# A change to a kernel

A Trainium2 kernel in raw Bass. Each change is traced through the code before it is run; then its result is given, and at the end why.

## The inputs

From the reference program:

~~~python
kernel_name = 'mk_adaln_d1_jaxref_r8_e971c3'
~~~

The reference program's inputs, by name, type and shape:

~~~text
L0_attn_x: float32 [1, 2048, 256]
L0_attn_w_qa: float32 [256, 96]
L0_attn_q_a_norm_w: float32 [96]
L0_attn_w_qb: float32 [96, 3072]
L0_attn_w_kva: float32 [256, 128]
L0_attn_kv_a_norm_w: float32 [64]
L0_attn_w_kvb: float32 [64, 4096]
L0_attn_w_o: float32 [2048, 256]
L0_ffn_w_gate: float32 [256, 8]
L0_ffn_wi_0: float32 [8, 256, 128]
L0_ffn_wi_1: float32 [8, 256, 128]
L0_ffn_wo: float32 [8, 128, 256]
L0_c: float32 [1, 256]
L0_wmod: float32 [256, 1536]
~~~

## The kernel

This version passes the check below. Parts that the changes do not touch are left out, as marked.

~~~python
import itertools
import math
from contextlib import ExitStack
import numpy as np
import concourse.bass as bass
import concourse.mybir as mybir
F32 = mybir.dt.float32
F32R = mybir.dt.float32r
BF16 = mybir.dt.bfloat16
F16 = mybir.dt.float16
U32 = mybir.dt.uint32
ACT = mybir.ActivationFunctionType
ALU = mybir.AluOpType
AXX = mybir.AxisListType.X
P = 128
S, D = 2048, 256
H, QL, KVL = 16, 96, 64
DN, DR, DV = 128, 64, 128
E, M = 8, 128
NT = S // P
NP = H // 2
KD = D // P
BT = 4
NB = NT // BT
BW = BT * P
SCALE = 1.0 / math.sqrt(DN + DR)
LN_EPS, RMS_EPS = 1e-5, 1e-6
# ... lines 28 to 34 stand in the diff
FIRST_UNIT = []
for _k, (_, _g, _) in enumerate(ITEMS):
    FIRST_UNIT.append(len(UNITS))
    UNITS += [(_k, 2 * _n, None) for _n in range(2 * _g)] + [(_k, BT * _g, 0), (_k, BT * _g + 2, 2)]
NU = len(UNITS)
FIRST_UNIT.append(NU)
CHUNKS = [(_k, _t, _c, BT if _c < _g else _t + 1) for _k, (_, _g, _) in enumerate(ITEMS) for _t in range(BT) for _c in range(_g + 1)]
NC = len(CHUNKS)
FIRST_CHUNK = [2 * u for u in FIRST_UNIT]
PT_RING, SHIFTS, Q_SLOTS, MAXIMA = 4, 4, 3, 4
AHEAD, PREP_AHEAD = 5, 6
# ... lines 46 to 52 stand in the diff
    PREP_ROUND[_p] = min([CHUNK_ROUND[FIRST_CHUNK[2 * _p]] - PREP_AHEAD] + [r - 4 for r in PREP_ROUND[_p + 1:_p + 2]])
ROUNDS = range(PREP_ROUND[0], NU + 2)
CHUNKS_AT = {r: [] for r in ROUNDS}
for _c, _r in enumerate(CHUNK_ROUND):
    CHUNKS_AT[_r].append(_c)
SHIFT_AT = {r: i for i, r in enumerate(SHIFT_ROUND)}
PREP_AT = {r + n: (p, n) for p, r in enumerate(PREP_ROUND) for n in range(4)}
ITEM_MAX_AT = {FIRST_UNIT[i] - AHEAD: i for i in range(NI)}
# ... lines 61 to 67 stand in the diff
def seen_by(n):
    use = WORK_ORDER[n]
    return {"max": "v", "shift": "a", "q": "va"}[use[0]] if use[0] != "q" or use[2] < 2 else ""
SEEN = {e: [0, *itertools.accumulate(e in seen_by(n) for n in range(len(WORK_ORDER)))] for e in "av"}
def live(u, half):
    d = UNITS[u][2]
    return 0 if d is None else (d + half) * P
def seed_on_vector(u):
    return UNITS[u][2] == 2
OPS = [0, *itertools.accumulate(1 if d is None else 2 for _, _, d in UNITS)]
SEEDS = {e: [0, *itertools.accumulate(seed_on_vector(u) == (e == "v") for u in range(NU))] for e in "av"}
ENDS = [0, *itertools.accumulate(d is not None for _, _, d in UNITS)]
def adaln_block_kernel(nc, x, w_qa, q_norm, w_qb, w_kva, kv_norm, w_kvb, w_o, w_gate, wi_0, wi_1, wo, c, wmod,
                       cos_t, sin_t, cos_k, sin_k, out):
    stack = ExitStack()
    def sb(scope, name, shape, dt=F32):
        return scope.enter_context(nc.sbuf_tensor(name, shape, dt))
    def sem(name):
        return stack.enter_context(nc.semaphore(name))
    with stack:
        pair0, pair1 = (stack.enter_context(nc.psum_tensor(f"pair{n}", [P, 2, BW], F32)) for n in range(2))
        bank = [pair[:, half, :] for pair in (pair0, pair1) for half in range(2)]
        bank += [stack.enter_context(nc.psum_tensor(f"bank{n}", [P, BW], F32)) for n in range(4, 8)]
        lat = sb(stack, "lat", [P, NT, H * KVL])
        w_vo = sb(stack, "w_vo", [P, NP, D])
        rowsum = sb(stack, "rowsum", [P, NT, H])
        ident = sb(stack, "ident", [P, P])
        gates = sb(stack, "gates", [P, 2, D])
# ... lines 96 to 108 left out
        wq_dram = nc.dram_tensor("wq_parts", (2, NP, QL, 3 * P), F32, kind="Internal").ap()
# ... lines 110 to 113 left out
def prepare(nc, sb, sem, k):
    bank, lat, ident, modc, gates, neg_half = k["bank"], k["lat"], k["ident"], k["modc"], k["gates"], k["neg_half"]
# ... lines 116 to 118 left out
    with ExitStack() as own:
# ... lines 120 to 135 left out
        wq_hi = sb(own, "wq_hi", [QL, NP, 3 * P], F32R)
        wq_lo = sb(own, "wq_lo", [QL, NP, 3 * P], F32R)
# ... lines 138 to 187 left out
        with nc.Block() as block:
            @block.sync
            def _(sp):
                sp.dma_start(wqb, k["w_qb"].rearrange("p (h n) -> p h n", h=H)).then_inc(ld_qb, 16)
                for kd in range(KD):
                    sp.dma_start(ccol[:, kd:kd + 1], k["c"][0, kd * P:kd * P + P].rearrange("(p a) -> p a", a=1)).then_inc(ld_c, 16)
                sp.dma_start(qnw[:, :], k["q_norm"].rearrange("(p a) -> p a", a=1)).then_inc(ld_qb, 16)
                sp.dma_start(wm, k["wmod"].rearrange("(k p) n -> p k n", p=P)).then_inc(ld_mod, 16)
                sp.dma_start(wa[:, :, 0:QL], k["w_qa"].rearrange("(k p) n -> p k n", p=P)).then_inc(ld_a, 16)
                sp.dma_start(wa[:, :, QL:], k["w_kva"].rearrange("(k p) n -> p k n", p=P)).then_inc(ld_a, 16)
                sp.dma_start(wov, k["w_o"].rearrange("(h p) n -> p h n", p=P)).then_inc(ld_o, 16)
                sp.wait_ge(wqh_ok, 4 + len(moves))
                sp.wait_ge(wql_ok, 4 + len(moves))
                for part, w in enumerate((wq_hi, wq_lo)):
                    raw = w[:, :, :].bitcast(F32)
                    sp.dma_start(wq_dram[part, 0:NP].rearrange("g p n -> p g n"), raw).then_inc(wq_out, 16)
                sp.wait_ge(wq_out, 32)
            @block.gpsimd
            def _(pool):
                pool.memset(ident[:, :], 0.0).then_inc(consts, 1)
                pool.memset(ident16[:, :], 0.0).then_inc(consts, 1)
                pool.memset(mask16[:, :], 0.0).then_inc(consts, 1)
                pool.memset(neg_half[:, :], -0.5).then_inc(consts, 1)
                pool.memset(values[:, :, 2 * KVL:], 1.0).then_inc(consts, 1)
                pool.wait_ge(consts, 5)
                for m in (ident, ident16):
                    pool.affine_select(out=m[:, :], in_=m[:, :], compare_op=ALU.not_equal, fill=1.0, base=0,
                                       pattern=[[-1, P]], channel_multiplier=1).then_inc(consts, 1)
                pool.affine_select(out=mask16[:, :], in_=mask16[:, :], compare_op=ALU.is_ge, fill=MASKED, base=0,
# ... lines 217 to 223 stand in the diff
                                       op=ALU.pow).then_inc(rms_ok, 1)
                    pool.wait_ge(kk_v, b * 12 + 12)
                    pool.tensor_tensor(out=kk[:, :, KVL:KVL + DR], in0=kk[:, :, KVL:KVL + DR], in1=krot[:, :, :],
                                       op=ALU.add).then_inc(kk_ok, 1)
                    pool.wait_ge(kk_a, b * (3 * BT) + 3 * BT)
                    vb = values[:, bass.ds(b * BT, BT), :]
                    pool.tensor_copy(vb[:, :, KVL:2 * KVL], kk[:, :, 0:KVL]).then_inc(vh_ok, 1)
                    pool.wait_ge(vh_ok, b + 1)
                    pool.tensor_tensor(out=vb[:, :, 0:KVL], in0=kk[:, :, 0:KVL], in1=vb[:, :, KVL:2 * KVL],
                                       op=ALU.subtract).then_inc(vl_ok, 1)
            @block.scalar
            def _(act):
                act.dma_start(kvnw[:, :], k["kv_norm"].rearrange("(p a) -> p a", a=1)).then_inc(ld_kvb, 16)
                act.dma_start(wkvb, k["w_kvb"].rearrange("p (h n) -> p h n", h=H)).then_inc(ld_kvb, 16)
                act.dma_start(xs[:, :, :], k["x"].rearrange("a (t p) d -> p (a t) d", p=P)).then_inc(ld_x, 16)
                act.dma_start(ck[:, :, :], k["cos_k"].rearrange("(t p) n -> p t n", p=P)).then_inc(ld_rope, 16)
                act.dma_start(sk[:, :, :], k["sin_k"].rearrange("(t p) n -> p t n", p=P)).then_inc(ld_rope, 16)
                act.wait_ge(ld_c, 16 * KD)
                act.activation(csilu[:, :], ccol[:, :], ACT.Silu).then_inc(silu_c, 1)
                for n, (kind, g) in enumerate(groups):
                    if n % 2 == 0:
                        act.wait_ge(wt_mm, n + 1)
# ... lines 246 to 257 left out
                    for kd in range(KD):
                        act.wait_ge(xt_mm, b * KD + kd + 1)
                        act.activation(ht[:, kd, :], bank[kd][:, :], ACT.Identity, scale=modc[:, 1, kd:kd + 1],
                                       bias=modc[:, 0, kd:kd + 1]).then_inc(ht_ok, 1)
                def turn(b, last):
                    for t in range(BT):
                        act.wait_ge(a_mm, b * BT + t + 1)
                        of = bank[2 + t][:, :]
                        for n, (a, w) in enumerate(((0, QL), (QL, KVL))):
                            act.activation(junk[:, t, a:a + w], of[:, a:a + w], ACT.Square, scale=1.0 / math.sqrt(w),
                                           accum_out=ms[:, t, n:n + 1]).then_inc(ms_ok, 1)
                    act.wait_ge(rms_ok, b + 1)
                    for t in range(BT):
                        of = bank[2 + t][:, :]
                        act.wait_ge(kk_v, b * (3 * BT) + 3 * t + 3)
                        act.activation(qn[:, t, :], of[:, 0:QL], ACT.Copy, scale=rms[:, t, 0:1]).then_inc(kk_a, 1)
                        for at in (0, KVL + DR):
                            act.activation(kk[:, t, at:at + KVL], of[:, QL:QL + KVL], ACT.Copy,
                                           scale=rms[:, t, 1:2]).then_inc(kk_a, 1)
                    if not last:
                        normed(b + 1)
                    for n, (hi, _) in enumerate(kt):
# ... lines 280 to 286 stand in the diff
            def _(dve):
                dve.sem_inc(lo_ok, 3)
                dve.wait_ge(ld_kvb, 32)
                dve.tensor_scalar(wkvb, wkvb, kvnw[:, :], None, ALU.mult).then_inc(wscaled, 1)
                dve.wait_ge(ld_qb, 32)
                dve.tensor_scalar(wqb, wqb, qnw[:, :], SCALE, ALU.mult, ALU.mult).then_inc(wscaled, 1)
                dve.wait_ge(silu_c, 1)
                for kd in range(KD):
                    dve.tensor_copy(crep[:, kd, :], csilu[:, kd:kd + 1].to_broadcast([P, P])).then_inc(crep_ok, 1)
                for n, (kind, g) in enumerate(groups):
                    if n % 2 == 1:
                        dve.wait_ge(wt_mm, n + 1)
                        to, of = group_out(kind, g)
                        dve.tensor_copy(to, of).then_inc(wt_v, 1)
                dve.wait_ge(ld_x, 16)
                for t in range(NT):
                    dve.bn_stats(stats[:, t, :], xs[:, t, :]).then_inc(st_ok, 1)
                dve.wait_ge(st_ok, NT)
                for t in range(NT):
                    dve.bn_aggr(mv[:, t, :], stats[:, t, :]).then_inc(mv_ok, 1)
                dve.wait_ge(mv_ok, NT)
                dve.tensor_scalar(rstd[:, :], mv[:, :, 1], LN_EPS, None, ALU.add).then_inc(var_ok, 1)
# ... lines 309 to 337 left out
                for n in range(NP // 2):
# ... lines 339 to 345 left out
                                          mv[:, bass.ds(b * BT + t, 1), 0:1].rearrange("p a n -> p (a n)"),
                                          rstd[:, bass.ds(b * BT + t, 1)], ALU.subtract, ALU.mult).then_inc(xn_ok, 1)
                def turn(b, last):
                    if not last:
                        dve.wait_ge(xt_mm, b * KD + KD)
                        dve.memset(turnstile[:, :], 0.0)
                        normalise(b + 1)
                    dve.wait_ge(ms_ok, b * 2 * BT + 2 * BT)
                    dve.tensor_scalar(rms[:, :, :], ms[:, :, :], RMS_EPS, None, ALU.add).then_inc(mse_ok, 1)
                    for t in range(BT):
                        rope = bank[2 + t][:, QL + KVL:QL + KVL + DR]
                        ckt = ck[:, bass.ds(b * BT + t, 1), :].rearrange("p a n -> p (a n)")
                        skt = sk[:, bass.ds(b * BT + t, 1), :].rearrange("p a n -> p (a n)").rearrange("p (i e) -> p i e", e=2)
                        dve.tensor_tensor(out=kk[:, t, KVL:KVL + DR], in0=rope, in1=ckt, op=ALU.mult).then_inc(kk_v, 1)
                        swapped = rope.rearrange("p (i e) -> p i e", e=2)
                        to = krot[:, t, :].rearrange("p (i e) -> p i e", e=2)
                        for e in range(2):
                            dve.tensor_tensor(out=to[:, :, e], in0=swapped[:, :, 1 - e], in1=skt[:, :, e],
                                              op=ALU.mult).then_inc(kk_v, 1)
                    for n, (hi, lo) in enumerate(kt):
                        dve.wait_ge(hi_ok, b * 3 + n + 1)
                        dve.tensor_tensor(out=block_of(lo, n, b), in0=product_of(n), in1=block_of(hi, n, b).bitcast(F32),
# ... lines 368 to 374 stand in the diff
            def _(pe):
                pe.wait_ge(consts, 8)
                pe.wait_ge(wscaled, 1)
                for kind, g in groups:
                    n, step, rows, of = {"q": (g, 4, QL, wqb), "k": (4 + g, 8, KVL, wkvb), "v": (6 + g, 8, KVL, wkvb)}[kind]
                    at = DN if kind == "v" else 0
                    if kind == "q":
                        pe.wait_ge(wscaled, 2)
                    for j in range(step):
                        last = pe.transpose(bank[n][:, j * (BW // step):j * (BW // step) + rows],
                                            of[:, step * g + j, at:at + P], ident[0:rows, 0:rows])
                    last.then_inc(wt_mm, 1)
                pe.wait_ge(wt_a, 4)
                pe.wait_ge(wt_v, 4)
                for g in range(2):
                    for j in range(8):
                        last = pe.matmul(bank[g][0:QL, j * KVL:j * KVL + KVL], wqb_t[:, 8 * g + j, :], wk_t[:, 8 * g + j, :],
                                         start=True, stop=True)
                    last.then_inc(abs_mm, 1)
                pe.wait_ge(ld_mod, 16)
                pe.wait_ge(silu_c, 1)
                for j, part in enumerate((0, 1, 3, 4)):
# ... lines 397 to 409 left out
                for n in range(NP // 2):
# ... lines 411 to 416 left out
                pe.wait_ge(vo_ok, NP // 2)
# ... lines 418 to 420 left out
                    for kd in range(KD):
                        for t in range(BT):
                            last = pe.transpose(bank[kd][:, t * P:t * P + P], xn[:, t, kd * P:kd * P + P], ident[:, :])
                        last.then_inc(xt_mm, 1)
                def turn(b, last_turn):
                    pe.wait_ge(ht_ok, b * KD + KD)
                    for t in range(BT):
                        for kd in range(KD):
                            last = pe.matmul(bank[2 + t][:, 0:QL + KVL + DR], ht[:, kd, t * P:t * P + P], wa[:, kd, :],
                                             start=(kd == 0), stop=(kd == KD - 1))
                        last.then_inc(a_mm, 1)
                    if not last_turn:
                        flip(b + 1)
                    pe.wait_ge(kk_ok, b + 1)
                    pe.wait_ge(kk_a, b * (3 * BT) + 3 * BT)
                    for n, at in enumerate((0, KVL)):
                        pe.wait_ge(lo_ok, b * 3 + 3)
                        for t in range(BT):
                            last = pe.transpose(bank[6 + n][:, t * P:t * P + P], kk[:, t, at:at + P], ident[:, :])
                        last.then_inc(kk_mm, 1)
                    pe.wait_ge(lo_ok, b * 3 + (3 + 1))
                    for t in range(BT):
# ... lines 443 to 449 stand in the diff
    bank, lat, rowsum, ident, wq_dram, values = k["bank"], k["lat"], k["rowsum"], k["ident"], k["wq_dram"], k["values"]
    ident16, mask16 = k["ident16"], k["mask16"]
    kt_hi, kt_lo = (k["kt_a_hi"], k["kt_b_hi"]), (k["kt_a_lo"], k["kt_b_lo"])
    ql = (k["ql_hi"], k["ql_lo"])
    s_pair = [k["pair0"], k["pair1"]]
    o_bank, work_bank = bank[4:6], bank[6:8]
    with ExitStack() as own:
        wq = [sb(own, f"wq_pair_{p}", [QL, 3 * P], F32R) for p in ("hi", "lo")]
        turn_by = sb(own, "turn_by", [P, 2, 2, BW])
        q_hi = sb(own, "q_hi", [P, Q_SLOTS, 2, BW], F32R)
        q_lo = sb(own, "q_lo", [P, Q_SLOTS, 2, BW], F32R)
        qf = sb(own, "qf", [P, 2, BW])
        pt = sb(own, "pt", [P, PT_RING, 2, BW])
        pt_lo = sb(own, "pt_lo", [P, PT_RING, 2, BW], F16)
        shift = sb(own, "shift", [P, SHIFTS, BW])
        mx = k["gates"][:, 0, 0:MAXIMA * BT * NG].rearrange("p (m t g) -> p m t g", t=BT, g=NG)
        nmx = sb(own, "nmx", [P, 2, BT])
        spread = sb(own, "spread", [P, 2, BT, P], F32R)
        ones_r = sb(own, "ones_r", [P, P], F32R)
        wq_in = sem("wq_in")
        turn_in = [sem(f"turn_in_{n}") for n in range(2)]
        q_sum = sem("q_sum")
# ... lines 472 to 476 left out
        work_done = sem("work_done")
        work_seen = {e: sem(f"work_seen_{e}") for e in "av"}
        item_max = sem("item_max")
# ... lines 480 to 486 left out
        def wait_seen(eng, n):
            use = WORK_ORDER[n]
# ... lines 489 to 495 left out
        with nc.Block() as block:
            @block.sync
            def _(sp):
                weights_of = None
                weights_in = 0
                for p, (hp, g) in enumerate(PAIRS):
                    if hp != weights_of:
                        weights_of, weights_in = hp, weights_in + 1
                        if p > 0:
                            sp.wait_ge(work_done, WORK[("q", p - 1, 2)] + 1)
                        for part in range(2):
                            sp.dma_start(wq[part][:, :].bitcast(F32), wq_dram[part, hp]).then_inc(wq_in, 16)
                    if p > 1:
                        sp.wait_ge(q_sum, 2 * p - 2)
                    for n, name in enumerate(("cos_t", "sin_t")):
                        of = k[name].rearrange("d (j g p) -> d j g p", j=BT, g=NG)[:, :, g, :]
                        for half in range(2):
                            sp.dma_start(turn_by[half * DR:half * DR + DR, p % 2, n, :].rearrange("d (j p) -> d j p", j=BT),
                                         of).then_inc(turn_in[p % 2], 16)
                sp.wait_ge(wq_in, 32 * weights_in)
                for n in range(2):
                    sp.wait_ge(turn_in[n], 64 * (len(PAIRS) // 2))
# ... lines 518 to 600 left out
            def _(dve):
# ... lines 602 to 624 left out
                def maximum(c):
                    item, t, part, n = CHUNKS[c]
                    w = WORK[("max", c)]
                    dve.wait_ge(work_done, w + 1)
                    dve.tensor_reduce(out=mx[:, item % MAXIMA, t, part:part + 1], in_=work_of(w)[:, 0:n * P], axis=AXX,
                                      op=ALU.max).then_inc(work_seen["v"], 1)
                def item_shift(item):
                    g = ITEMS[item][1]
                    wait_seen(dve, WORK[("max", FIRST_CHUNK[item + 1] - 1)])
                    dve.tensor_reduce(out=nmx[:, item % 2, :], in_=mx[:, item % MAXIMA, :, 0:g + 1], axis=AXX, op=ALU.max,
                                      negate=True).then_inc(item_max, 1)
                    dve.wait_ge(item_max, item + 1)
                    if item > 1:
                        dve.wait_ge(work_done, WORK[("shift", item - 2)] + 1)
                    dve.tensor_tensor(out=spread[:, item % 2], in0=ident[:, :].unsqueeze(1).to_broadcast([P, BT, P]),
                                      in1=nmx[:, item % 2, :].unsqueeze(2).to_broadcast([P, BT, P]),
                                      op=ALU.mult).then_inc(spread_ok, 1)
                def seed(u):
                    item = UNITS[u][0]
                    dve.wait_ge(exp_done, OPS[u - 1])
                    wait_seen(dve, WORK[("shift", item)])
                    dve.tensor_copy(s_pair[u % 2][:, :, 2 * P:],
                                    shift[:, item % SHIFTS:item % SHIFTS + 1, 2 * P:].to_broadcast([P, 2, 2 * P])).then_inc(seeded["v"], 1)
                def evacuate(u):
                    item, _, d = UNITS[u]
                    hp, g, h = ITEMS[item]
                    of = o_bank[d // 2][:, :].rearrange("p (t m) -> p t m", t=2)
                    tiles = slice(BT * g + d, BT * g + d + 2)
                    head = 2 * hp + h
                    dve.wait_ge(pv_done, u + 1)
                    dve.tensor_reduce(out=lat[:, tiles, head * KVL:head * KVL + KVL],
                                      in_=of[:, :, 0:2 * KVL].rearrange("p t (a n) -> p t n a", a=2), axis=AXX,
# ... lines 657 to 664 stand in the diff
                    if part < 3:
                        query_turn(p, part)
                    if 0 <= r + 2 < NU and seed_on_vector(r + 2):
                        seed(r + 2)
                    if r >= 2 and UNITS[r - 2][2] is not None:
                        evacuate(r - 2)
            @block.tensor
            def _(pe):
                def query_products(p, part):
                    hp, g = PAIRS[p]
                    n = WORK[("q", p, part)]
                    if part == 0:
                        loads = 1 + sum(a[0] != b[0] for a, b in zip(PAIRS[:p], PAIRS[1:p + 1]))
                        pe.wait_ge(wq_in, 32 * loads)
                    if n >= 2:
                        wait_seen(pe, n - 2)
                    w = [wq[a][:, part * P:part * P + P] for a in range(2)]
                    x = [ql[a][:, g * BW:g * BW + BW] for a in range(2)]
                    for m, (a, b) in enumerate(((0, 0), (0, 1), (1, 0))):
                        last = pe.matmul(work_of(n)[:, :], w[a], x[b], start=(m == 0), stop=(m == 2))
                    last.then_inc(work_done, 1)
                def maximum(c):
                    item, t, part, n = CHUNKS[c]
                    _, g, h = ITEMS[item]
                    w = WORK[("max", c)]
                    wait_seen(pe, w - 2)
                    if c == FIRST_CHUNK[item]:
                        pe.wait_ge(q_hi_ok, item + 1)
                    cols = max(n * P, 2 * P)
                    to, diagonal = work_of(w), part == g
                    q = q_hi[:, item // 2 % Q_SLOTS, h, t * P:t * P + P]
                    last = pe.matmul(to[:, 0:cols], q, kt_hi[h][:, part * BW:part * BW + cols], start=True, stop=not diagonal)
                    if diagonal:
                        last = pe.matmul(to[:, (n - 1) * P:n * P], ident16[:, :], mask16[:, :], start=False, stop=True)
                    last.then_inc(work_done, 1)
# ... lines 700 to 725 left out
                    item, j, d = UNITS[u]
                    at = u % PT_RING
                    if u == FIRST_UNIT[item] and item > 0:
                        pe.wait_ge(o_seen, 4 * item)
                    for half in range(2):
                        pe.wait_ge(low_ok, OPS[u + 1] - (0 if d is None or half else 1))
                        for t in range(0 if d is None else d + half, BT):
                            to, col = o_bank[t // 2], (t % 2) * 2 * P
                            mine = slice(t * P, t * P + P)
                            end = d is not None and t == d + half
                            pe.matmul(to[:, col:col + 2 * KVL + 1], cut(pt[:, at, half, mine]), values[:, j + half, 0:2 * KVL + 1],
                                      start=(u == FIRST_UNIT[item] and half == 0 and t % 2 == 0), stop=False, skip_group_check=True)
                            last = pe.matmul(to[:, col + KVL:col + 2 * KVL + 1], pt_lo[:, at, half, mine],
                                             values[:, j + half, KVL:2 * KVL + 1], start=False, stop=end, skip_group_check=True)
                    last.then_inc(pv_done, 1)
                pe.wait_ge(consts_ok, 1)
                for pair in s_pair:
                    for half in range(2):
                        last = pe.matmul(pair[:, half, :], ones_r[:, :], kt_hi[0][:, 0:BW], start=True, stop=True)
                last.then_inc(opened, 1)
                for r in ROUNDS:
# ... lines 747 to 753 stand in the diff
                    p, part = PREP_AT.get(r, (0, 3))
                    if part < 3:
                        query_products(p, part)
                    if r >= 2:
                        weigh(r - 2)
def cut(a):
    return a.bitcast(BF16).rearrange("p (n e) -> p n e", e=2)[:, :, 1]
def experts(nc, sb, sem, k):
    bank, lat, rowsum, ident, gates = k["bank"], k["lat"], k["rowsum"], k["ident"], k["gates"]
    modc, neg_half, turnstile = k["modc"], k["neg_half"], k["turnstile"]
    up_bank = ((bank[0], bank[1]), (bank[6], bank[7]))
    down_bank, front_bank = bank[2:4], bank[4:6]
    with ExitStack() as own:
        xs = sb(own, "xs_again", [P, NT, D])
        w_vo = k["w_vo"]
        wvo_hi = sb(own, "wvo_hi", [P, NP, D], F32R)
        wvo_lo = sb(own, "wvo_lo", [P, NP, D], F32R)
        wi_hi = [sb(own, f"wi_{n}_hi", [P, KD, E, M], F32R) for n in range(2)]
        wi_lo = [sb(own, f"wi_{n}_lo", [P, KD, E, M], F32R) for n in range(2)]
        wo_hi = sb(own, "wo_hi", [P, E, D], F32R)
        wo_lo = sb(own, "wo_lo", [P, E, D], F32R)
# ... lines 775 to 778 left out
        lat_hi = sb(own, "lat_hi", [P, NP, P], F32R)
        lat_lo = sb(own, "lat_lo", [P, NP, P], F32R)
# ... lines 781 to 824 left out
        inner_ok = sem("inner_ok")
        inh_ok, inl_ok = sem("inh_ok"), sem("inl_ok")
        down_mm = sem("down_mm")
        down_read = sem("down_read")
        lat_slots = ((lat_hi, lat_lo), tuple(w[:, :, :].rearrange("p a (j n) -> p (a j) n", n=P) for w in (inner_hi, inner_lo)))
        def lat_slot(t, first):
            return lat_slots[t % 2 if first else 0]
        def att_bank(t, first):
            return down_bank[t % 2] if first else front_bank[0]
        PASSES = ((0, 0), (0, 1), (1, 0))
        front_tile = {e: e for e in range(BT)}
        NORM_AT = BT
        with nc.Block() as block:
            @block.sync
            def _(sp):
                sp.dma_start(xs[:, :, :], k["x"].rearrange("a (t p) d -> p (a t) d", p=P)).then_inc(dma["x2_in"], 16)
                for i, (n, kd) in enumerate(pieces):
                    if i == len(stage):
                        sp.wait_ge(w_lo, 1)
                        sp.dma_start(wo[:, :, :], k["wo"].rearrange("e p d -> p e d")).then_inc(dma["wo_in"], 16)
                    if i >= len(stage):
                        sp.wait_ge(w_lo, 2 + i - len(stage))
# ... lines 847 to 853 stand in the diff
            @block.gpsimd
            def _(pool):
                pool.iota(places[:, :], pattern=[[1, E]], base=0, channel_multiplier=0).then_inc(place_i, 1)
                pool.wait_ge(place_i, 1)
                pool.tensor_copy(placesf[:, :], places[:, :]).then_inc(place_f, 1)
                pool.memset(euler[:, :], math.e).then_inc(place_f, 1)
                def normalise_sums(f, t):
                    pool.wait_ge(flipped, f * (2 * BT) + (2 * t + 2))
                    tile = bass.ds(f * BT + t, 1)
                    pool.tensor_tensor(out=lat_n[:, t % 2], in0=lat[:, tile, :].rearrange("p a (h n) -> p (a h) n", h=H),
                                       in1=rden[:, tile, :].rearrange("p a h -> p (a h)").unsqueeze(2).to_broadcast([P, H, KVL]),
                                       op=ALU.mult).then_inc(latn_ok, 1)
                def turn(f, last):
                    for t in (2, 3):
                        normalise_sums(f, t)
                    pool.wait_ge(var2_ok, f + 1)
                    pool.tensor_tensor(out=rstd[:, :], in0=rstd[:, :], in1=neg_half[:, 0:BT], op=ALU.pow).then_inc(rstd2_ok, 1)
                    if not last:
                        for t in (0, 1):
                            normalise_sums(f + 1, t)
                    pool.wait_ge(gap_ok, f + 1)
                    pool.tensor_tensor(out=ratio[:, :], in0=euler[:, :], in1=gap[:, :], op=ALU.pow).then_inc(ratio_ok, 1)
                pool.wait_ge(place_f, 2)
                pool.wait_ge(rden_ok, 1)
# ... lines 878 to 884 stand in the diff
            def _(act):
                def flip_high(f, t, first=False):
                    if not first:
                        act.wait_ge(att_mm, f * BT + t)
                    elif t >= 2:
                        act.wait_ge(att_mm, t - 1)
                    for half in range(2):
                        act.wait_ge(flipped, f * (2 * BT) + (4 + 2 * t + half + 1))
                        act.activation(lat_slot(t, first)[0][:, 4 * half:4 * half + 4, :].rearrange("p j n -> p (j n)"),
                                       front_bank[half][:, :], ACT.Copy).then_inc(lath_ok, 1)
                def normed(f):
                    for kd in range(KD):
                        act.wait_ge(xt2_mm, f * KD + (kd + 1))
                        act.activation(ht[:, kd, :], front_bank[kd][:, :], ACT.Identity, scale=modc[:, 3, kd:kd + 1],
                                       bias=modc[:, 2, kd:kd + 1]).then_inc(ht2_ok, 1)
                def normed_high(f):
                    act.wait_ge(ht2_ok, f * KD + KD)
                    for kd in range(KD):
                        act.activation(ht_hi[:, kd, :], ht[:, kd, :], ACT.Copy).then_inc(hth_ok, 1)
                def expert_silu(b, e):
                    act.wait_ge(up_mm, b * E + (e + 1))
                    act.wait_ge(inl_ok, b * E + (e + 1))
# ... lines 907 to 915 left out
                            flip_high(f, front_tile[e])
                        if e == E - 2 and not last:
                            act.wait_ge(up_mm, b * E + E)
                            normed_high(f)
                        if e < E - 1:
                            expert_silu(b, e + 1)
                            expert_high(b, e + 1)
                        elif not last:
                            expert_silu(f, 0)
                            expert_high(f, 0)
                        if e == NORM_AT and not last:
                            normed(f)
                act.activation(wvo_hi[:, :, :], w_vo[:, :, :], ACT.Copy).then_inc(w_hi, 1)
                flip_high(0, 0, True)
                for i, (n, kd) in enumerate(pieces):
                    if i + 1 < BT:
                        flip_high(0, i + 1, True)
                    act.wait_ge(wi_in[i], 16)
                    act.activation(wi_hi[n][:, kd], stage[i % len(stage)], ACT.Copy).then_inc(w_hi, 1)
                normed(0)
                normed_high(0)
                act.wait_ge(whole_ok, 1)
# ... lines 938 to 944 stand in the diff
            def _(dve):
                def flip_low(f, t, first=False):
                    hi, lo = (w[:, :, :].rearrange("p j n -> p (j n)") for w in lat_slot(t, first))
                    for half in range(2):
                        at = slice(half * BW, half * BW + BW)
                        dve.wait_ge(lath_ok, f * (2 * BT) + (2 * t + half + 1))
                        dve.tensor_tensor(out=lo[:, at], in0=front_bank[half][:, :], in1=hi[:, at].bitcast(F32),
                                          op=ALU.subtract).then_inc(latl_ok, 1)
                def add_attention(f, t, first=False):
                    tile = xs[:, bass.ds(f * BT + t, 1), :].rearrange("p a d -> p (a d)")
                    dve.wait_ge(att_mm, f * BT + (t + 1))
                    dve.tensor_tensor(out=tile, in0=att_bank(t, first)[:, 0:D], in1=tile, op=ALU.add).then_inc(y_ok, 1)
                    dve.wait_ge(y_ok, f * BT + (t + 1))
                    dve.memset(turnstile[:, :], 0.0)
                    dve.bn_stats(stats[:, t, :], tile).then_inc(st2_ok, 1)
                def normalise(f):
                    dve.wait_ge(st2_ok, f * BT + BT)
                    dve.memset(turnstile[:, :], 0.0)
                    for t in range(BT):
                        dve.bn_aggr(mv[:, t, :], stats[:, t, :]).then_inc(mv2_ok, 1)
                    dve.wait_ge(mv2_ok, f * BT + BT)
                    dve.tensor_scalar(rstd[:, :], mv[:, :, 1], LN_EPS, None, ALU.add).then_inc(var2_ok, 1)
# ... lines 967 to 1051 left out
                    n, kd = pieces[i]
                    dve.wait_ge(w_hi, 2 + i)
                    dve.tensor_tensor(out=wi_lo[n][:, kd], in0=stage[i % len(stage)], in1=wi_hi[n][:, kd].bitcast(F32),
                                      op=ALU.subtract).then_inc(w_lo, 1)
                flip_low(0, 0, True)
                dve.wait_ge(dma["x2_in"], 16)
                for t in range(BT):
                    if t + 1 < BT:
                        flip_low(0, t + 1, True)
                    add_attention(0, t, True)
                    if t < len(pieces) - 1:
                        piece_low(t)
                piece_low(len(pieces) - 1)
                normalise(0)
                dve.wait_ge(dma["wo_in"], 16)
                dve.tensor_tensor(out=wo[:, :, :], in0=wo[:, :, :],
                                  in1=gates[:, 1:2, :].to_broadcast([P, E, D]), op=ALU.mult).then_inc(whole_ok, 1)
                normed_low(0)
                dve.wait_ge(w_hi, 2 + len(pieces))
                dve.tensor_tensor(out=wo_lo[:, :, :], in0=wo[:, :, :], in1=wo_hi[:, :, :].bitcast(F32),
                                  op=ALU.subtract).then_inc(w_lo, 1)
                dve.wait_ge(place_f, 2)
# ... lines 1074 to 1080 stand in the diff
            def _(pe):
                def flip(f, t, first=False):
                    pe.wait_ge(latn_ok, f * BT + (t + 1))
                    if t > 0 and first:
                        pe.wait_ge(lath_ok, 2 * t)
                        pe.wait_ge(latl_ok, 2 * t)
                    elif t > 0:
                        pe.wait_ge(y_ok, f * BT + t)
                    flat = lat_n[:, t % 2].rearrange("p h n -> p (h n)")
                    for half in range(2):
                        for j in range(4):
                            at = (4 * half + j) * P
                            last = pe.transpose(front_bank[half][:, j * P:j * P + P], flat[:, at:at + P], ident[:, :])
                        last.then_inc(flipped, 1)
                def project(f, t, first=False):
                    pe.wait_ge(lath_ok, f * (2 * BT) + (2 * t + 2))
                    pe.wait_ge(latl_ok, f * (2 * BT) + (2 * t + 2))
                    if first and t >= 2:
                        pe.wait_ge(y_ok, t - 1)
                    for g in range(NP):
                        for a, w in PASSES:
                            last = pe.matmul(att_bank(t, first)[:, 0:D], lat_slot(t, first)[a][:, g, :], (wvo_hi, wvo_lo)[w][:, g, :],
                                             start=(g == 0 and a == w), stop=(g == NP - 1 and a == 1))
# ... lines 1104 to 1148 left out
                            up(b, e + 1)
                        elif not last:
                            up(f, 0)
                        if e in front_tile and not last:
                            project(f, front_tile[e])
                        if e == NORM_AT + 1 and not last:
                            flip_normed(f)
                        down(b, e)
                        if e == E - 2 and not last:
                            gate(f)
                pe.sem_inc(flipped, 4)
                pe.sem_inc(down_mm, 2 * BT)
                flip(0, 0, True)
                for t in range(BT):
                    if t + 1 < BT:
                        flip(0, t + 1, True)
                    if t == 0:
                        pe.wait_ge(w_lo, 1)
                    project(0, t, True)
                flip_normed(0)
                pe.wait_ge(dma["wg_in"], 16)
                gate(0)
# ... lines 1171 to 1177 stand in the diff
         "L0_attn_w_kvb", "L0_attn_w_o", "L0_ffn_w_gate", "L0_ffn_wi_0", "L0_ffn_wi_1", "L0_ffn_wo", "L0_c", "L0_wmod"]
def rotary_tables():
    inv = (np.float32(1.0) / np.float32(10000.0) ** (np.arange(0, DR, 2, dtype=np.float32) / np.float32(DR))).astype(np.float32)
    freqs = np.outer(np.arange(S, dtype=np.float32), inv).astype(np.float32)
    emb = np.concatenate((freqs, freqs), -1)
    return np.cos(emb).astype(np.float32), np.sin(emb).astype(np.float32)
def kernel(**inputs):
    import concourse.bacc as bacc
    from concourse.bass_utils import run_bass_kernel_spmd
    nc = bacc.Bacc("TRN2", target_bir_lowering=False, num_devices=1)
    cos, sin = rotary_tables()
    signs = np.where(np.arange(DR) % 2 == 0, np.float32(-1), np.float32(1))
    grouped = [np.ascontiguousarray(t.reshape(BT, NG, P, DR).transpose(3, 1, 0, 2).reshape(DR, S)) for t in (cos, sin)]
    tables = {"rope_cos_by_feature": grouped[0], "rope_sin_by_feature": grouped[1],
              "rope_cos_by_token": cos, "rope_sin_by_token": sin * signs}
    arrays = {f"in_{n}": np.ascontiguousarray(inputs[n]) for n in NAMES} | tables
    args = [nc.dram_tensor(n, a.shape, mybir.dt.from_np(a.dtype), kind="ExternalInput").ap() for n, a in arrays.items()]
    out = nc.dram_tensor("out_0", (1, S, D), F32, kind="ExternalOutput").ap()
    adaln_block_kernel(nc, *args, out)
    result = run_bass_kernel_spmd(nc, [arrays], core_ids=[0])
    return result.results[0]["out_0"]
~~~

## The check

Each version is built for the chip and then run in the instruction-level simulator with its race detector on. The run must end, and the outputs must be finite and agree with the reference within bounds. A version can fail by a data race, a semaphore race, a deadlock, NaN or inf, wrong values, a read of memory that it has not written, or a refusal by the build. The simulator fills memory that was never written with NaN and refuses most reads of bytes that still belong to an earlier tile.

## Change 1, to the kernel above

~~~diff
--- before.py
+++ after.py
@@ -28,7 +28,7 @@
 MASKED = -1.0e30
 P_SCALE = 1024.0
 NG = NT // BT
-PAIRS = [(hp, g) for hp in range(NP) for g in (3, 1, 2, 0)]
+PAIRS = [(hp, g) for hp in range(NP) for g in ((3, 1, 2, 0) if hp else (0, 1, 2, 3))]
 ITEMS = [(hp, g, h) for hp, g in PAIRS for h in range(2)]
 NI = len(ITEMS)
 UNITS = []
@@ -46,7 +46,8 @@
 CHUNK_ROUND = [0] * NC
 for _c in reversed(range(NC)):
     _due = FIRST_UNIT[CHUNKS[_c][0]] - AHEAD
-    CHUNK_ROUND[_c] = _due if _c + 2 >= NC else min(_due, CHUNK_ROUND[_c + 1], CHUNK_ROUND[_c + 2] - 1)
+    _most = 3 if _c < FIRST_CHUNK[6] else 2
+    CHUNK_ROUND[_c] = _due if _c + _most >= NC else min(_due, CHUNK_ROUND[_c + 1], CHUNK_ROUND[_c + _most] - 1)
 SHIFT_ROUND = [FIRST_UNIT[i] - 3 for i in range(NI)]
 PREP_ROUND = [0] * len(PAIRS)
 for _p in reversed(range(len(PAIRS))):
@@ -61,7 +62,7 @@
 assert len(SHIFT_AT) == len(ITEM_MAX_AT) == NI and len(PREP_AT) == 4 * len(PAIRS)
 WORK_ORDER = []
 for _r in ROUNDS:
-    WORK_ORDER += [("max", c) for c in CHUNKS_AT[_r]]
+    WORK_ORDER += [("max", c) for half in range(2) for c in CHUNKS_AT[_r][half::2]]
     WORK_ORDER += [("shift", SHIFT_AT[_r])] if _r in SHIFT_AT else []
     WORK_ORDER += [("q", *PREP_AT[_r])] if _r in PREP_AT and PREP_AT[_r][1] < 3 else []
 WORK = {w: n for n, w in enumerate(WORK_ORDER)}
@@ -217,7 +218,7 @@
                                    pattern=[[-1, P]], channel_multiplier=1).then_inc(consts, 1)
                 pool.wait_ge(var_ok, 1)
                 pool.tensor_tensor(out=rstd[:, :], in0=rstd[:, :], in1=neg_half[:, :], op=ALU.pow).then_inc(rstd_ok, 1)
-                with pool.Fori(0, NB) as b:
+                for b in range(NB):
                     pool.wait_ge(mse_ok, b + 1)
                     pool.tensor_tensor(out=rms[:, :, :].rearrange("p t n -> p (t n)"),
                                        in0=rms[:, :, :].rearrange("p t n -> p (t n)"), in1=neg_half[:, 0:2 * BT],
@@ -280,7 +281,7 @@
                         act.wait_ge(kk_mm, b * 3 + n + 1)
                         act.activation(block_of(hi, n, b), product_of(n), ACT.Copy).then_inc(hi_ok, 1)
                 normed(0)
-                with act.Fori(0, NB - 1) as b:
+                for b in range(NB - 1):
                     turn(b, False)
                 turn(NB - 1, True)
             @block.vector
@@ -368,7 +369,7 @@
                                           op=ALU.subtract).then_inc(lo_ok, 1)
                 dve.wait_ge(rstd_ok, 1)
                 normalise(0)
-                with dve.Fori(0, NB - 1) as b:
+                for b in range(NB - 1):
                     turn(b, False)
                 turn(NB - 1, True)
             @block.tensor
@@ -443,7 +444,7 @@
                         last = pe.transpose(bank[6][0:QL, t * P:t * P + P], qn[:, t, :], ident[:, :])
                     last.then_inc(kk_mm, 1)
                 flip(0)
-                with pe.Fori(0, NB - 1) as b:
+                for b in range(NB - 1):
                     turn(b, False)
                 turn(NB - 1, True)
 def attend(nc, sb, sem, k):
@@ -657,8 +658,9 @@
                                       op=ALU.add).then_inc(o_seen, 1)
                     dve.tensor_copy(rowsum[:, tiles, head:head + 1], of[:, :, 2 * KVL:2 * KVL + 1]).then_inc(o_seen, 1)
                 for r in ROUNDS:
-                    for c in CHUNKS_AT[r]:
-                        maximum(c)
+                    for half in range(2):
+                        for c in CHUNKS_AT[r][half::2]:
+                            maximum(c)
                     if r in ITEM_MAX_AT:
                         item_shift(ITEM_MAX_AT[r])
                     p, part = PREP_AT.get(r, (0, 4))
@@ -747,7 +749,7 @@
                     for half in range(2):
                         if 0 <= r < NU:
                             scores(r, half)
-                        for c in CHUNKS_AT[r][half:half + 1]:
+                        for c in CHUNKS_AT[r][half::2]:
                             maximum(c)
                     if r in SHIFT_AT:
                         shift_rows(SHIFT_AT[r])
@@ -847,7 +849,7 @@
                     sp.dma_start(stage[i % len(stage)], k[f"wi_{n}"].rearrange("e (k p) m -> k p e m", p=P)[kd]).then_inc(wi_in[i], 16)
                 sp.dma_start(wg[:, :, :], k["w_gate"].rearrange("(k p) e -> p k e", p=P)).then_inc(dma["wg_in"], 16)
                 rows = k["out"].rearrange("a (t p) d -> p (a t) d", p=P)
-                with sp.Fori(0, NB) as b:
+                for b in range(NB):
                     sp.wait_ge(down_read, b * (BT * E) + (BT + BT * E))
                     sp.dma_start(rows[:, bass.ds(b * BT, BT), :], xs[:, bass.ds(b * BT, BT), :]).then_inc(dma["out_ok"], 16)
                 sp.wait_ge(dma["out_ok"], 16 * NB)
@@ -878,7 +880,7 @@
                 for t in (0, 1):
                     normalise_sums(0, t)
                 pool.wait_ge(rden_ok, 2)
-                with pool.Fori(0, NB - 1) as f:
+                for f in range(NB - 1):
                     turn(f, False)
                 turn(NB - 1, True)
             @block.scalar
@@ -938,7 +940,7 @@
                 act.activation(wo_hi[:, :, :], wo[:, :, :], ACT.Copy).then_inc(w_hi, 1)
                 expert_silu(0, 0)
                 expert_high(0, 0)
-                with act.Fori(0, NB - 1) as b:
+                for b in range(NB - 1):
                     turn(b, False)
                 turn(NB - 1, True)
             @block.vector
@@ -1074,7 +1076,7 @@
                 choose(0)
                 expert_inner(0, 0)
                 expert_low(0, 0)
-                with dve.Fori(0, NB - 1) as b:
+                for b in range(NB - 1):
                     turn(b, False)
                 turn(NB - 1, True)
             @block.tensor
@@ -1171,7 +1173,7 @@
                 pe.wait_ge(w_lo, 1 + len(pieces))
                 up(0, 0)
                 pe.wait_ge(w_lo, 2 + len(pieces))
-                with pe.Fori(0, NB - 1) as b:
+                for b in range(NB - 1):
                     turn(b, False)
                 turn(NB - 1, True)
 NAMES = ["L0_attn_x", "L0_attn_w_qa", "L0_attn_q_a_norm_w", "L0_attn_w_qb", "L0_attn_w_kva", "L0_attn_kv_a_norm_w",
~~~

### Trace

1. The diff in order.
   - `PAIRS`: head pair 0 runs g = 0, 1, 2, 3.
   - `CHUNK_ROUND`: up to three chunks per round below `FIRST_CHUNK[6]`.
   - `WORK_ORDER`: a round's chunks are listed even positions first, then odd. This sets the indices `w`, the work banks and the `SEEN` counts.
   - `prepare`: the Fori loops on Pool, ACT, DVE and PE become Python loops.
   - `attend` DVE: `maximum(c)` is issued in `[half::2]` order; it touches `mx` and `work_seen["v"]`.
   - `attend` PE: the slice `[half:half + 1]` becomes `[half::2]`; it touches `work_done`, `q_hi` and the work banks.
   - `experts`: the Fori loops on SP, Pool, ACT, DVE and PE become Python loops.

2. Item tables. An item has 2g+2 units, so `FIRST_UNIT` = 0, 2, 4, 8, 12, 18, 24, 32, 40, and `FIRST_CHUNK` = 0, 4, 8, 16, 24, 36, 48, 64, 80. `FIRST_CHUNK[6]` is 48. Due rounds (`FIRST_UNIT - 5`) are -5, -3, -1, 3, 7, 13, 19, 27, 35.

3. Chunk rounds. From chunk 48 on the rate is two: 64..79 fall in rounds 20..27 and 48..63 in 12..19. Chunk 47 gets min(13, 12, CR[50]-1 = 12) = 12, so round 12 holds 47, 48, 49. Below that:
   - 44-46 in 11, 41-43 in 10, 38-40 in 9, 36-37 in 8;
   - 33-35 in 7, 30-32 in 6, 27-29 in 5, 24-26 in 4;
   - 21-23 in 3, 18-20 in 2, 16-17 in 1;
   - 13-15 in -1, 10-12 in -2, 7-9 in -3;
   - 4-6 in -4, 1-3 in -5, and 0 in -6.

   No round has more than three.

4. Do the three engines agree on order? For round -5, `WORK_ORDER` gives 1, 3, 2. PE takes [1, 3] at half 0 and [2] at half 1. DVE takes [1, 3], then [2]. The orders match, so `work_done` and the w-2 bank reuse stay aligned, and no order mismatch makes a deadlock.

5. Are rings overrun by the earlier chunks?
   - `mx` has four slots. Item 4 starts in round 4 while item 0 is reduced in round -5. Item 5 starts in 8 against item 1 in -3. Item 6 starts in 12 against item 2 in -1. Item 8 starts in 28 against item 4 in 7.
   - `PREP_ROUND` is -13, -9, -2, 6, 22 for pairs 0 to 4. Query slot 0 is refilled in rounds 6..9 and its last scores are units 0..3. Slot 1 is refilled from 22 and its units are 4..11.

   The rings have room by schedule. The waits that guard the query slots are in lines left out.

6. `item_shift` on DVE. It runs at `ITEM_MAX_AT`, round `FIRST_UNIT - 5`, and starts with `wait_seen(dve, WORK[("max", FIRST_CHUNK[item + 1] - 1)])`. Is the last-numbered chunk still the last one reduced? For item 0 that is chunk 3, in round -5. By step 4 DVE issues 1, 3, 2 and then `item_shift(0)`. `SEEN` counts entries through chunk 3's work index, and chunk 2's index is one higher. With chunk 0 in round -6, the wait is met once 0, 1 and 3 have incremented; the increment of chunk 2 is not required.

7. What is read there? Item 0 has g = 0, so its chunks are t = 0..3, part 0. `maximum(2)` writes `mx[:, 0, 2, 0:1]` and increments `work_seen["v"]`. The very next DVE compute instruction is the `tensor_reduce` over `mx[:, 0, :, 0:1]` into `nmx`, which reads that column. Before the change the order was 2, 3 and the wait on chunk 3 covered everything. The Trainium skill's VectorE page says that the drain between two Vector instructions does not make a same-engine read-after-write safe, and that a semaphore or an intervening operation removes the stale read. Neither stands between these two.

8. Could another wait close it? Inside `item_shift` the later waits, on `item_max` and on `work_done`, come after the read. `maximum(2)` waits for `work_done` before its own reduce, not after it. The body of `wait_seen` is partly left out, but its argument names chunk 3's entry, and `SEEN` is a prefix count for that entry. The read stays unordered against the write. The same shape recurs for item 2 in round -1: the order is 13, 15, 14 and the wait names 15. Item 3 (21, 23, 22) and item 4 (33, 35, 34) repeat it. Item 5 ends in round 12 with 47 first, so it closes.

9. PE `maximum`: `if c == FIRST_CHUNK[item]: pe.wait_ge(q_hi_ok, item + 1)`. In round -3 the list is 7, 8, 9 and the issue order is 7, 9, 8. Chunk 9 belongs to item 2 and reads `q_hi` slot 1 before chunk 8 makes the wait for 3. Chunk 4 had only required 2. The `wait_seen` on max entries follows DVE reductions. The writer of `q_hi` is in lines left out, so a transitive order cannot be excluded, yet no printed wait supplies one. In round 12 chunk 49 likewise precedes 48. This is a second possible race of the same kind.

10. Fori hunks. `turn(NB - 1, True)` already used these bodies with an integer, including `bass.ds(b * BT + t, 1)` on DVE. With b = 0, 1, 2 the waits such as `kk_a` ≥ 12, 24, 36 and `lo_ok` ≥ 4, 7, 10 have the loop's values. SP's `down_read` targets are 36, 68, 100, 132, and `out_ok` ends at 64. These hunks close.

11. Pair order elsewhere. Group g selects `ql` columns g*512, the `turn_by` group and the `lat` tiles 4g.., all indexed by `PAIRS` or `ITEMS`. SP still loads weights once per head pair. For pair 0 the count `loads` is 1. This closes.

12. Forecast. The fault met first is the missing order between the reduce of chunk 2 and the item 0 maximum in round -5. It stands in the static instruction order, so every schedule has it. The `q_hi` read of chunk 9 comes later and is only possible. A stale maximum might leave values acceptable, but the race detector should report the unordered `mx` access before any output is compared.

Verdict before the run: it fails with a data race (chance of passing: 4 in 100).

### Result

The version failed with a data race.

~~~text
RaceCondition: Single-core race (core 0)
READ(gates) without proper synchronization with prior op WRITE(gates) which is DVE instruction #161, but this READ is only synchronized with DVE instructions through #160.
Prior Instruction I-4329 : DVE TensorReduce wait:S[work_done]>=10 out=[dt.float32@gates_set+8:[[512, 128], [1, 1]]] in=[dt.float32@bank7_set:[[512, 128], [1, 384]]] op=AluOpType.max axis=AxisListType.X  update:S[work_seen_v]++1
Current Instruction I-4331 : DVE TensorReduce wait:S[work_seen_v]>=7 out=[dt.float32@nmx_set:[[8, 128], [1, 4]]] in=[dt.float32@gates_set:[[512, 128], [4, 4], [1, 1]]] op=AluOpType.max axis=AxisListType.X negate=True  update:S[item_max]++1
~~~

## Trying a fix

Steps 6 and 7 found this: I-4329 is chunk 2's reduce, `work_done` 10; I-4331 waits only for `work_seen_v` 7. The repair tried is to name the item's highest work index. Step 9's slip, `q_hi_ok` tied to the lowest-numbered chunk, is mended alongside by the lowest work index.

~~~diff
--- before.py
+++ after.py
@@ -632,5 +632,5 @@
                 def item_shift(item):
                     g = ITEMS[item][1]
-                    wait_seen(dve, WORK[("max", FIRST_CHUNK[item + 1] - 1)])
+                    wait_seen(dve, max(WORK[("max", c)] for c in range(FIRST_CHUNK[item], FIRST_CHUNK[item + 1])))
                     dve.tensor_reduce(out=nmx[:, item % 2, :], in_=mx[:, item % MAXIMA, :, 0:g + 1], axis=AXX, op=ALU.max,
                                       negate=True).then_inc(item_max, 1)
@@ -691,5 +691,5 @@
                     w = WORK[("max", c)]
                     wait_seen(pe, w - 2)
-                    if c == FIRST_CHUNK[item]:
+                    if w == min(WORK[("max", m)] for m in range(FIRST_CHUNK[item], FIRST_CHUNK[item + 1])):
                         pe.wait_ge(q_hi_ok, item + 1)
                     cols = max(n * P, 2 * P)
~~~

For item 0 the wait becomes 8, which chunk 2's reduce supplies before the item maximum is issued, so it closes without a deadlock. Chunk 9 now waits for `q_hi_ok` 3, which preparation in rounds -9 to -6 should have produced by round -3. Each item keeps one such wait. The remaining risk lies in left-out guards on query slots or shifts that may also assume that chunk numbers follow issue order. Chance of passing: 77 in 100.

The patched version passed the check.

The pass confirms the cure of the `mx` race: `item_shift` now waits for the latest entry in `WORK_ORDER` among an item's chunks, and the strided order stays; the patched version was not run on a chip. The `q_hi_ok` hunk was not tested alone, so its need is unproven, and its forecast of the producing rounds guesses at left-out lines. The issue order itself, in `WORK_ORDER` and both loops, is another place to mend.

## Why change 1 failed

The deciding rule is that a prefix wait covers only what is issued up to the named entry. It follows from the code, and the message confirms it. Before the change a round held at most two chunks, whose issue order was ascending, so an item's last-numbered chunk was also its last issued.

The VectorE page says that the drain does not make a same-engine read-after-write safe, so a chip is exposed too. The effect on the output was not measured.

The trace in hindsight. The forecast was right, and steps 6 and 7 decided it. One sentence of step 7 is false: before the change item 0 had g = 3 and sixteen chunks, so its wait named chunk 15, not chunk 3. The point it serves stands, since with ascending order the last-numbered chunk was also the last issued. Step 10 is too broad where it says that `turn(NB - 1, True)` already used these bodies with an integer: the Pool loop in `prepare` and the SP output loop have no such call, and a call with `last` true skips what stands under `if not last`.

Step 8 leaned on a `wait_seen` body that is partly left out; the printed wait of 7 settles it. Its repeats for items 2, 3 and 4 recount correctly but were not run in the failing version, since the check stopped at item 0. The same patched line covers them, and the patched version passed.

Step 9's second suspicion, chunk 9 issued before chunk 8's `q_hi_ok` wait, rests on left-out lines and stays open for the failing version. The patched version does not have it, because the wait now stands at the chunk of each item that is issued first, 9 for item 2 and 49 for item 6.

To carry over. When a change reorders the work inside a round, or lets more of it in, recheck every counted wait that names the highest-numbered item as if it were issued last, and every wait tied to the lowest-numbered one as if it were issued first. List by hand the rounds in which an item starts or ends, since a single round may miss the fault: round 12 closes for item 5 where round -5 fails for item 0. Do not count on same-engine issue order to cover the read.
